# A change to a kernel

A Trainium2 kernel in raw Bass. Each change is traced through the code before it is run; then its result is given, and at the end why.

## The inputs

From the reference program:

~~~python
kernel_name = 'mk_gps_d1_gnn_r8_8fad8c'
~~~

The reference program's inputs, by name, type and shape:

~~~text
x: float32 [6250, 256]
src: int32 [200000]
dst: int32 [200000]
L0_gnn_W0: float32 [256, 256]
L0_gnn_att_src0: float32 [4, 64]
L0_gnn_att_dst0: float32 [4, 64]
L0_gnn_bias0: float32 [256]
L0_gnn_ln_g0: float32 [256]
L0_gnn_ln_b0: float32 [256]
L0_gnn_W1: float32 [256, 256]
L0_gnn_att_src1: float32 [4, 64]
L0_gnn_att_dst1: float32 [4, 64]
L0_gnn_bias1: float32 [256]
L0_gnn_ln_g1: float32 [256]
L0_gnn_ln_b1: float32 [256]
L0_gnn_W2: float32 [256, 256]
L0_gnn_att_src2: float32 [1, 256]
L0_gnn_att_dst2: float32 [1, 256]
L0_gnn_bias2: float32 [256]
L0_gnn_ln_g2: float32 [256]
L0_gnn_ln_b2: float32 [256]
L0_mix_Wqkv: float32 [768, 256]
L0_mix_ln1_g: float32 [256]
L0_mix_ln1_b: float32 [256]
L0_mix_W1: float32 [256, 256]
L0_mix_b1: float32 [256]
L0_mix_W2: float32 [256, 256]
L0_mix_b2: float32 [256]
L0_mix_ln2_g: float32 [256]
L0_mix_ln2_b: float32 [256]
L0_ffn_gamma: float32 [256]
L0_ffn_beta: float32 [256]
L0_ffn_Wr: float32 [256, 8]
L0_ffn_br: float32 [8]
L0_ffn_W1: float32 [8, 256, 512]
L0_ffn_b1: float32 [8, 512]
L0_ffn_W2: float32 [8, 512, 256]
L0_ffn_b2: float32 [8, 256]
~~~

## The kernel

This version passes the check below. Parts that the changes do not touch are left out, as marked.

~~~python
from contextlib import ExitStack
from itertools import zip_longest
import concourse.bass as bass
from concourse import mybir
F32 = mybir.dt.float32
BF16 = mybir.dt.bfloat16
I32 = mybir.dt.int32
ALU = mybir.AluOpType
ACT = mybir.ActivationFunctionType
AX = mybir.AxisListType
P = 128
N = 6250
# ... lines 13 to 17 left out
H = 4
D = C // H
RW = C + H
GE = 2 * P
GW = RW + H
TG = -(-E // GE)
WG = 10
WS = 2 * WG
NW = -(-(TG + NB - 1) // WG)
NG = NW * WG
# ... lines 28 to 33 left out
RING = 4
# ... lines 35 to 49 left out
class Phase:
# ... lines 51 to 62 left out
    def ps(self, name, shape, dt=F32):
        return self.ctx.enter_context(self.nc.psum_tensor(f"{self.name}_{name}", shape, dt))
# ... lines 65 to 69 left out
def prepare_walk(nc, src, dst, st, dr):
    pad_rows = TG + 1
    with Phase(nc, "walk") as ph:
# ... lines 73 to 88 left out
        wordF = ph.sb("wordF", [P, NW, WG])
        wordS = ph.sb("wordS", [P, NW])
        pow2 = ph.sb("pow2", [P, WG])
# ... lines 92 to 102 left out
        before = ph.sb("before", [1, 2], BF16)
        ps_row = ph.ps("ps_row", [P, 2, 512])
        ps_col = ph.ps("ps_col", [P, 512])
        ps_tr = ph.ps("ps_tr", [P, 4, 512])
# ... lines 107 to 182 left out
        def _(g):
# ... lines 184 to 187 left out
            g.iota(iota_g[:, :], [[1, GC * P]], base=0, channel_multiplier=0,
                   allow_small_or_imprecise_dtypes=True).then_inc(iotas, 1)
            g.iota(iota_gp[:, :], [[P, GC]], base=0, channel_multiplier=1,
                   allow_small_or_imprecise_dtypes=True).then_inc(iotas, 1)
            g.iota(st["iota"][:, :], [[1, P]], base=0, channel_multiplier=0,
# ... lines 193 to 197 left out
            g.iota(st["lane"][:, :], [[0, 1]], base=0, channel_multiplier=1,
# ... lines 199 to 203 left out
            g.iota(threshold[:, :], [[P, TC]], base=1, channel_multiplier=1,
# ... lines 205 to 217 left out
        def _(v):
            ch = Chain(v, dve)
            v.memset(ones[:, :], 1.0).then_inc(iotas, 1)
            for n in range(1, WG):
# ... lines 222 to 237 left out
            ch.link(v.tensor_scalar(blk[:, :], blk[:, :], float(NB - 1), float(P), ALU.min, ALU.mult))
# ... lines 239 to 243 left out
            rb = row_blk[:, 0:NG].rearrange("p (w g) -> p w g", g=WG)
            ch.add(v.tensor_copy(wordF[:, :, 0:1], rb[:, :, 0:1]))
            ch.link(v.tensor_tensor(wordF[:, :, 1:WG], rb[:, :, 1:WG], rb[:, :, 0:WG - 1], ALU.subtract))
            ch.link(v.tensor_tensor(wordF[:, :, 1:WG], wordF[:, :, 1:WG],
                                    pow2[:, 1:WG].unsqueeze(1).broadcast_to([P, NW, WG - 1]), ALU.mult))
# ... lines 249 to 265 left out
            v.tensor_scalar(lane[:, :, 0, :], last[:, :, :, :].rearrange("p c j e -> p (c j) e"), -BIG, None, ALU.mult
                            ).then_inc(lanes_ready, 1)
            for m, edge in ((1, 0), (2, P - 1)):
                v.tensor_tensor(lane[:, :, m, :], nodes, nodes[:, :, edge:edge + 1].broadcast_to([P, GC * 2, P]), ALU.is_equal
                                ).then_inc(same, 1)
            for m in (1, 2):
                v.wait_ge(same, m)
                v.tensor_scalar(lane[:, :, m, :], lane[:, :, m, :], 1.0, BIG, ALU.subtract, ALU.mult).then_inc(lanes_ready, 1)
# ... lines 274 to 315 left out
def broadcast_row(vec):
    return vec.rearrange("(a n) -> a n", a=1).broadcast_to([P, vec.shape[0]])
# ... lines 318 to 342 left out
def node_phase(nc, layer, st, io, dr):
    first, final = layer == 0, layer == 3
    acc, AD, own, terms = st["acc"], st["AD"], st["own"], st["terms"]
    with Phase(nc, f"node{layer}") as ph:
# ... lines 347 to 370 left out
        psA = [ph.ps(f"psA{k}", [P, 512]) for k in range(2)]
        psB = [ph.ps(f"psB{k}", [P, 512]) for k in range(2)]
        psW = ph.ps("psW", [P, 512])
        psS = ph.ps("psS", [P, 512])
# ... lines 375 to 403 left out
        def head_view(ap):
            return ap.rearrange("p (h f) -> p h f", h=H)[:, :, 0:D]
# ... lines 406 to 408 left out
        def _(sp):
# ... lines 410 to 412 left out
            if not final:
                sp.dma_start(W[:, :, :], W_dram.rearrange("(k p) o -> p k o", p=P)).then_inc(weights_in, 16)
                sp.wait_ge(att_clear, 1)
                for n, a in enumerate((a_src, a_dst)):
                    if heads == H:
                        for h in range(H):
                            o = (h * D) % P
                            sp.dma_start(att[o:o + D, h * D // P, n * H + h:n * H + h + 1],
# ... lines 421 to 467 left out
        def _(v):
            v.sem_inc(h_ready, 1)
            c0 = Chain(v, pre)
            if not final:
# ... lines 472 to 474 left out
                for k in range(2):
                    for n in range(2):
# ... lines 477 to 479 left out
                        else:
                            v.tensor_copy(by_head(Wx[:, k, 0:RW])[:, :, D], sc).then_inc(wx_ready, 1)
                    v.tensor_copy(head_view(Wx[:, k, 0:RW]), by_head(W[:, k, :])).then_inc(wx_ready, 1)
            if not first:
                sums = acc[:, :, 0:RW].rearrange("p b (h f) -> p b h f", h=H)[:, :, :, D]
                c0.add(v.tensor_tensor(tu[:, :, :], own[:, :, :], AD[:, :, :], ALU.add))
                c0.link(v.tensor_scalar(zr[:, :, :], sums, 0.5, 1.0, ALU.is_ge, ALU.subtract))
                c0.add(v.scalar_tensor_tensor(out=lr[:, :, :], in0=tu[:, :, :], scalar=SLOPE, in1=tu[:, :, :],
                                              op0=ALU.mult, op1=ALU.max))
                c0.link(v.scalar_tensor_tensor(out=most[:, :, :], in0=zr[:, :, :], scalar=BIG, in1=acc[:, :, RW:GW],
                                               op0=ALU.mult, op1=ALU.add))
# ... lines 491 to 494 left out
                c0.link(v.tensor_tensor(zr[:, :, :], sums, es[:, 1, :, :], ALU.mult))
# ... lines 496 to 498 left out
                for k in range(2):
                    c0.add(v.tensor_tensor(es[:, k, :, :], es[:, k, :, :], zr[:, :, :], ALU.mult))
# ... lines 501 to 504 left out
            def gather_in(i, slot, last):
# ... lines 506 to 510 left out
                else:
                    o = O[:, slot, :]
                    oh = by_head(o)
                    a = acc[:, bass.ds(b, 1), 0:RW].rearrange("p a (h f) -> p (a h) f", h=H)[:, :, 0:D]
                    e, z = (es[:, k, bass.ds(b, 1), :].rearrange("p a h -> p (a h)").unsqueeze(2).broadcast_to([P, H, D])
                            for k in range(2))
                    ch.add(v.tensor_tensor(oh, head_view(rows[:, slot, :]), e, ALU.mult))
                    yield
                    ch.add(v.tensor_tensor(a, a, z, ALU.mult))
# ... lines 520 to 532 left out
            def finish(i, slot, last):
# ... lines 534 to 545 left out
                if first:
                    v.tensor_scalar(hn, o, mv[:, slot, 0:1], rstd[:, slot, :], ALU.subtract, ALU.mult).then_inc(h_ready, 1)
                else:
                    ch.add(v.scalar_tensor_tensor(out=o, in0=o, scalar=mv[:, slot, 0:1], in1=vecs[:, 1, :],
                                                  op0=ALU.subtract, op1=ALU.mult))
                    yield
                    ch.wait()
                    ch.add(v.scalar_tensor_tensor(out=o, in0=o, scalar=rstd[:, slot, :], in1=vecs[:, 2, :],
                                                  op0=ALU.mult, op1=ALU.add))
# ... lines 555 to 577 left out
                v.wait_ge(ext_ready, NB + 2)
                c0.link(v.tensor_copy(terms[:, :, :, 0], AD[:, :, :]))
                c0.link(v.tensor_tensor(tu[:, :, :], AD[:, :, :], terms[:, :, :, 0], ALU.subtract))
                c0.link(v.tensor_copy(terms[:, :, :, 1], tu[:, :, :]))
                c0.link(v.tensor_tensor(terms[:, :, :, 2], tu[:, :, :], terms[:, :, :, 1], ALU.subtract))
        @block.scalar
        def _(a):
            a.wait_ge(consts, 1 + first)
            if not final:
                for s in (hT_ready, ext_ready):
                    a.sem_inc(s, 2)
            if not first:
                a.wait_ge(pre, 7)
                a.activation(es[:, :, :, :].rearrange("p k b h -> p (k b h)"), gaps[:, :, :, :].rearrange("p k b h -> p (k b h)"),
                             ACT.Exp).then_inc(es_ready, 1)
            def std(slot, b):
                a.wait_ge(stats_ready, b + 1)
                a.activation(sd[:, slot, :], mv[:, slot, 1:2], ACT.Sqrt, bias=eps[:, :]).then_inc(sd_ready, 1)
            std(0, 0)
            def step(i, slot, last):
                b = TILE_RING * i + slot
                if not last:
                    std((slot + 1) % TILE_RING, b + 1)
                if final:
                    return
                a.wait_ge(turned, b + 3)
                a.wait_ge(projected, b + 1)
                a.activation(hT[:, slot, :, :].rearrange("p a b -> p (a b)"), psA[slot % 2][:, 0:C], ACT.Copy).then_inc(hT_ready, 1)
                if slot or not is_zero(i):
                    extend(i - (slot == 0), (slot - 1) % TILE_RING)
            def extend(i, slot):
                b = TILE_RING * i + slot
                a.wait_ge(projected, b + 3)
                if not is_zero(i):
                    a.wait_ge(ext_out[slot], 16 * i)
                scores = by_head(psB[slot % 2][:, 0:RW])[:, :, D]
                a.activation(AD[:, bass.ds(b, 1), :].rearrange("p a h -> p (a h)"), psB[slot % 2][:, RW:RW + H], ACT.Copy)
                a.activation(own[:, bass.ds(b, 1), :].rearrange("p a h -> p (a h)"), scores, ACT.Copy)
                a.activation(ext[:, slot, :], psB[slot % 2][:, 0:RW], ACT.Copy).then_inc(ext_ready, 1)
            over_ring(a, step, peeled=2)
            if not final:
                extend(NB // TILE_RING, 0)
        @block.tensor
        def _(pe):
            if final:
                return
            pe.sem_inc(turned, 2)
            pe.sem_inc(projected, 2)
            pe.wait_ge(weights_in, 16 * (1 + n_att))
            for k in range(2):
                for o in range(2):
                    mm = pe.transpose(psW[:, (o * 2 + k) * P:(o * 2 + k + 1) * P], W[:, k, o * P:(o + 1) * P], st["ident"][:, :])
            mm.then_inc(w_turned, 1)
            pe.wait_ge(wT_ready, 1)
            for k in range(2):
                for o in range(2):
                    mm = pe.matmul(psS[:, k * 2 * H:(k + 1) * 2 * H], WT[:, o, k * P:(k + 1) * P], att[:, o, :],
                                   start=(o == 0), stop=(o == 1))
            mm.then_inc(w_scored, 1)
            pe.wait_ge(wx_ready, 6)
            def step(i, slot, last):
                b = TILE_RING * i + slot
                pe.wait_ge(h_ready, b + 2)
                pe.wait_ge(hT_ready, b + 1)
                for k in range(2):
                    mm = pe.transpose(psA[slot % 2][:, k * P:(k + 1) * P], Hn[:, slot, k * P:(k + 1) * P], st["ident"][:, :])
                mm.then_inc(turned, 1)
                if slot or not is_zero(i):
                    project(b - 1, slot - 1)
            def project(b, slot):
                pe.wait_ge(hT_ready, b + 3)
                pe.wait_ge(ext_ready, b + 1)
                for k in range(2):
                    mm = pe.matmul(psB[slot % 2][:, 0:RW + H], hT[:, slot % TILE_RING, k, :], Wx[:, k, :], start=(k == 0), stop=(k == 1))
                mm.then_inc(projected, 1)
            over_ring(pe, step, peeled=2)
            project(NB - 1, 0)
def wait_past(eng, sem, count):
    if not isinstance(count, int) or count > 0:
        eng.wait_ge(sem, count)
# ... lines 658 to 664 stand in the diff
        G = [ph.sb(f"G{r}", [P, WS, GW]) for r in range(RING)]
        index = [ph.sb(f"index{r}", [P, WS], I32) for r in range(RING)]
        node = [ph.sb(f"node{r}", [P, WG, KEPT], BF16) for r in range(RING)]
        masks = ph.sb("masks", [P, RING, 1 + 3 * P], BF16)
        links = ph.sb("links", [P, RING, 2, WS], BF16)
        rels = ph.sb("rels", [P, WS * P], BF16)
        OHT = ph.sb("OHT", [P, WS, P], BF16)
        OH = ph.sb("OH", [P, WS, P])
        front = [ph.sb(f"front{r}", [P, P]) for r in range(RING)]
        alpha = [ph.sb(f"alpha{r}", [P, H, LANES]) for r in range(RING)]
        ad = ph.sb("ad", [P, H, WS])
        tu = ph.sb("tu", [P, H, WS])
        diff = ph.sb("diff", [P, H, WS])
        run = ph.sb("run", [P, P])
        seg = ph.sb("seg", [P, P])
        half = ph.sb("half", [P, P])
        greatest = ph.sb("greatest", [P, P])
        starts = ph.sb("starts", [P, LANES])
        ends = ph.sb("ends", [P, LANES])
        onto = ph.sb("onto", [P, 1 + WS])
        back = ph.sb("back", [P, LANES])
        left = ph.sb("left", [P, LANES])
        right = ph.sb("right", [P, LANES])
        leftT = ph.sb("leftT", [P, LANES])
        rightT = ph.sb("rightT", [P, LANES])
        drop = ph.sb("drop", [P, 1])
        dropped = ph.sb("dropped", [P, H])
        fade = ph.sb("fade", [P, H])
        ps_x = ph.ps("ps_x", [P, 512])
        ps_turn, ps_fade = ps_x[:, 0:P], ps_x[:, P:P + H]
        ps_m = ph.ps("ps_m", [P, 512])
# ... lines 696 to 701 stand in the diff
        masks_in = [ph.sem(f"masks_in{r}") for r in range(RING)]
        rels_in = ph.sem("rels_in")
        node_ready = ph.sem("node_ready")
        front_ready = ph.sem("front_ready")
        oht_ready = ph.sem("oht_ready")
        oh_ready = ph.sem("oh_ready")
        ad_spread = ph.sem("ad_spread")
        ad_ready = ph.sem("ad_ready")
        tu_ready = ph.sem("tu_ready")
        alpha_ready = ph.sem("alpha_ready")
        turned = ph.sem("turned")
        ran = ph.sem("ran")
        seg_ready = ph.sem("seg_ready")
        edges_turned = ph.sem("edges_turned")
        scanned = ph.sem("scanned")
        reach_ready = ph.sem("reach_ready")
        carried = ph.sem("carried")
        reach_turned = ph.sem("reach_turned")
        half_ready = ph.sem("half_ready")
        greatest_ready = ph.sem("greatest_ready")
        drop_ready = ph.sem("drop_ready")
        dropped_ready = ph.sem("dropped_ready")
        turned_back = ph.sem("turned_back")
        diff_ready = ph.sem("diff_ready")
        topped = ph.sem("topped")
        weights_ready = ph.sem("weights_ready")
        fade_spread = ph.sem("fade_spread")
        fade_ready = ph.sem("fade_ready")
        faded = ph.sem("faded")
        weighed = ph.sem("weighed")
        summed = ph.sem("summed")
        added = ph.sem("added")
        passed_pool = ph.sem("passed_pool")
        passed_sp = ph.sem("passed_sp")
# ... lines 736 to 741 stand in the diff
            rounds = (NW - ahead) // RING
            for w in range(-early, RING):
                step(w // RING, w % RING)
            with eng.Fori(1, rounds) as i:
                for n in range(RING):
                    step(i, n)
            for w in range(RING * rounds, NW):
                step(w // RING, w % RING)
        def later(i, n, k):
            return i + (n + k) // RING, (n + k) % RING
        def exists(i, n, k=0):
            return not isinstance(i, int) or 0 <= RING * i + n + k < NW
        def blocks_of(eng, w):
            word = eng.value_load(words[0:1, bass.ds(w, 1)], min_val=0, max_val=64 * 2 ** (WG - 1) - 1)
            b = eng.snap(word & 63)
            for g in range(WG):
                b = nc.s_assert_within(b, 0, NB - 1, skip_runtime_bounds_check_because=ROWS_SEEN)
                yield b
                if g < WG - 1:
                    b = eng.snap(b + ((word >> (6 + g)) & 1))
        @block.sync
        def _(sp):
            def load_masks(i, n):
                w = RING * i + n
                if not isinstance(w, int) or w >= RING:
                    wait_apart(sp, greatest_ready, w - RING + 1, passed_sp)
                for h in range(H):
                    sp.dma_start(masks[LANES * h:LANES * h + WS, n, 1:1 + 3 * P], dr["lanes"][bass.ds(w * WS, WS), :]
                                 ).then_inc(masks_in[n], 16)
                for h in range(H):
                    for k, row in ((0, LANES * h), (1, LANES * h + LANES - 1)):
                        sp.dma_start(links[row:row + 1, n, :, :], dr["links"][k:k + 1, :, bass.ds(w * WS, WS)]
                                     ).then_inc(masks_in[n], 16)
            def load_rels(i, n):
                w = RING * i + n
                if not isinstance(w, int) or w > 0:
                    wait_apart(sp, front_ready, w, passed_sp)
                    wait_apart(sp, oht_ready, 2 * w, passed_sp)
                sp.dma_start(rels[:, :], dr["rel"][bass.ds(w * WG, WG), :].rearrange("(a g) e -> a (g e)", a=1)
                             .broadcast_to([P, WS * P])).then_inc(rels_in, 16)
            load_rels(0, 0)
            sp.wait_ge(cleared, 2)
            for n in range(RING):
                load_masks(0, n)
            def step(i, n):
                if exists(i, n) and exists(i, n, RING):
                    load_masks(i + 1, n)
                if exists(i, n, RING):
                    load_rels(i + 1, n)
            over_windows(sp, step, RING, 3)
        @block.gpsimd
        def _(g):
            def step(i, n):
                w = RING * i + n
                g.wait_ge(index_ready, w + 1)
                for k in range(CHUNKS):
                    if not isinstance(i, int) or i > 0:
                        wait_apart(g, summed, WG * (w - RING) + 2 * k + 2, passed_pool)
                    for s in range(4 * k, 4 * k + 4):
                        g.indirect_dma_start(G[n][:, s, 0:RW], None, dr["rows"],
                                             bass.IndirectOffsetOnAxis(index[n][:, s:s + 1], 0)).then_inc(gathered[n], 16)
            over_windows(g, step, 0, 0)
        @block.scalar
        def _(a):
            def make_index(i, n):
                w = RING * i + n
                wait_past(a, gathered[n], 16 * WS * i)
                a.activation(index[n][:, :], srcT[:, bass.ds(w * WG, WG), :].rearrange("p g j -> p (g j)"), ACT.Copy
                             ).then_inc(index_ready, 1)
            def load_node(i, n):
                w = RING * i + n
                wait_past(a, ad_spread, w - RING + 1)
                for g, b in enumerate(blocks_of(a, w)):
                    ins = a.activation(node[n][:, g, :], terms[:, bass.ds(b, 1), :, :].rearrange("p a h k -> p (a h k)"), ACT.Copy)
                ins.then_inc(node_ready, 1)
# ... lines 817 to 822 stand in the diff
                a.wait_ge(fade_spread, w + 1)
                if exists(i, n, 1):
                    a.wait_ge(turned, w + 2)
                wait_past(a, faded, w)
                a.activation(fade[:, :], ps_fade, ACT.Exp).then_inc(fade_ready, 1)
            for n in range(RING):
                make_index(0, n)
            for n in range(RING):
                load_node(0, n)
            def step(i, n):
                if exists(i, n) and exists(i, n, RING):
                    make_index(i + 1, n)
                    load_node(i + 1, n)
                if exists(i, n, 1):
                    exponentials(*later(i, n, 1))
                    fades(*later(i, n, 1))
            over_windows(a, step, RING, 1)
        @block.tensor
        def _(pe):
            def spread_ad(i, n):
                w = RING * i + n
                pe.wait_ge(oht_ready, 2 * w + 2)
                pe.wait_ge(node_ready, w + 1)
                wait_past(pe, ad_ready, w)
                for s in range(WS):
                    mm = pe.matmul(ps_ad[:, s * KEPT:(s + 1) * KEPT], OHT[:, s, :], node[n][:, s // 2, :], start=True, stop=True)
                mm.then_inc(ad_spread, 1)
            def turn(i, n):
                w = RING * i + n
                pe.wait_ge(alpha_ready, w + 1)
                wait_past(pe, ran, w)
                wait_past(pe, fade_ready, w - 1)
                pe.transpose(ps_turn, alpha[n][:, :, :].rearrange("p h s -> p (h s)"), ident[:, :]).then_inc(turned, 1)
            def turn_back(i, n):
                w = RING * i + n
                pe.wait_ge(greatest_ready, w + 1)
                wait_past(pe, diff_ready, w)
                wait_past(pe, topped, w)
                pe.transpose(ps_back, greatest[:, :], ident[:, :]).then_inc(turned_back, 1)
            def spread_fade(i, n):
                w = RING * i + n
                pe.wait_ge(front_ready, w + 1)
                pe.wait_ge(dropped_ready, w + 1)
                wait_past(pe, fade_ready, w)
                wait_past(pe, ran, w + 1)
                pe.matmul(ps_fade, front[n][:, :], dropped[:, :], start=True, stop=True).then_inc(fade_spread, 1)
            def sums(i, n, groups):
                w = RING * i + n
                for g in groups:
                    if g == 0:
                        pe.wait_ge(topped, w + 1)
# ... lines 874 to 882 stand in the diff
                here = exists(i, n)
                if here:
                    sums(i, n, range(0, 1))
                if exists(i, n, 2):
                    spread_ad(*later(i, n, 2))
                if here:
                    sums(i, n, range(1, 5))
                if exists(i, n, 1):
                    turn_back(*later(i, n, 1))
                if here:
                    sums(i, n, range(5, 7))
                if exists(i, n, 1):
                    spread_fade(*later(i, n, 1))
                if exists(i, n, 2):
                    turn(*later(i, n, 2))
                if here:
                    sums(i, n, range(7, 10))
            over_windows(pe, step, 2, 2)
        @block.vector
        def _(v):
            v.memset(masks[:, :, :], 0.0).then_inc(cleared, 1)
            v.memset(links[:, :, :, :], 0.0).then_inc(cleared, 1)
            for n in range(RING):
                v.memset(alpha[n][:, :, :], 0.0).then_inc(cleared, 1)
            v.memset(onto[:, 0:1], -BIG).then_inc(cleared, 1)
# ... lines 908 to 919 stand in the diff
                    v.tensor_scalar(OHT[:, s, :].rearrange("p s e -> p (s e)"), rels[:, c * WG * P:(c + 1) * WG * P], lane[:, 0:1],
                                    None, ALU.is_equal).then_inc(oht_ready, 1)
            def sum_ad(i, n):
                w = RING * i + n
                v.wait_ge(ad_spread, w + 1)
                v.tensor_reduce(ad[:, :, :], ps_ad[:, 0:WS * KEPT].rearrange("p (s h k) -> p h s k", h=H, k=3), AX.X, ALU.add
                                ).then_inc(ad_ready, 1)
            def sum_scores(i, n):
                w = RING * i + n
                v.wait_ge(ad_ready, w + 1)
                v.wait_ge(gathered[n], 16 * WS * i + 16 * WS)
                v.tensor_tensor(tu[:, :, :], ad[:, :, :], scores(n), ALU.add).then_inc(tu_ready, 1)
            def leak(i, n):
                w = RING * i + n
                v.wait_ge(tu_ready, w + 1)
                v.scalar_tensor_tensor(out=alpha[n][:, :, 0:WS], in0=tu[:, :, :], scalar=SLOPE, in1=tu[:, :, :],
                                       op0=ALU.mult, op1=ALU.max).then_inc(alpha_ready, 1)
            def scan_on(i, n):
                w = RING * i + n
                v.wait_ge(turned, w + 1)
                v.wait_ge(masks_in[n], 16 * 3 * H * i + 16 * 3 * H)
                wait_past(v, fade_ready, w)
                v.tensor_tensor_scan(run[:, :], masks[:, n, 0:P], ps_turn, -BIG, ALU.add, ALU.max).then_inc(ran, 1)
            def scan_back(i, n):
                w = RING * i + n
                v.wait_ge(ran, w + 1)
                v.tensor_tensor_scan(seg[:, ::-1], masks[:, n, 1:1 + P][:, ::-1], run[:, ::-1], -BIG, ALU.add, ALU.max
                                     ).then_inc(seg_ready, 1)
            def turn_edges(i, n):
                w = RING * i + n
                v.wait_ge(seg_ready, w + 1)
                v.transpose(starts[:, :], seg[:, 0:LANES]).then_inc(edges_turned, 1)
                v.transpose(ends[:, :], seg[:, P - LANES:P]).then_inc(edges_turned, 1)
            def scan_lanes(i, n):
                w = RING * i + n
                v.wait_ge(edges_turned, 2 * w + 2)
                wait_past(v, carried, w)
                v.tensor_tensor_scan(onto[:, 1:1 + WS], links[:, n, 0, :], ends[:, 0:WS], onto[:, 0:1], ALU.add, ALU.max
                                     ).then_inc(scanned, 1)
                v.tensor_tensor_scan(back[:, 0:WS][:, ::-1], links[:, n, 0, :][:, ::-1], starts[:, 0:WS][:, ::-1], -BIG,
                                     ALU.add, ALU.max).then_inc(scanned, 1)
            def reach(i, n):
                w = RING * i + n
                v.wait_ge(scanned, 2 * w + 2)
                v.tensor_tensor(left[:, 0:WS], onto[:, 0:WS], links[:, n, 1, :], ALU.add).then_inc(reach_ready, 1)
                v.tensor_tensor(right[:, 0:WS], back[:, 1:1 + WS], links[:, n, 1, :], ALU.add).then_inc(reach_ready, 1)
            def turn_reach(i, n):
                w = RING * i + n
                v.wait_ge(reach_ready, 2 * w + 2)
                v.transpose(leftT[:, :], left[:, :]).then_inc(reach_turned, 1)
                v.transpose(rightT[:, :], right[:, :]).then_inc(reach_turned, 1)
                v.tensor_copy(onto[:, 0:1], onto[:, WS:WS + 1]).then_inc(carried, 1)
            def join_left(i, n):
                w = RING * i + n
                v.wait_ge(reach_turned, 2 * w + 2)
                v.scalar_tensor_tensor(out=half[:, :], in0=masks[:, n, 1 + P:1 + 2 * P], scalar=leftT[:, LANES - 1:LANES],
                                       in1=seg[:, :], op0=ALU.add, op1=ALU.max).then_inc(half_ready, 1)
            def join_right(i, n):
                w = RING * i + n
                v.wait_ge(half_ready, w + 1)
                wait_past(v, turned_back, w)
                v.scalar_tensor_tensor(out=greatest[:, :], in0=masks[:, n, 1 + 2 * P:1 + 3 * P], scalar=rightT[:, 0:1],
                                       in1=half[:, :], op0=ALU.add, op1=ALU.max).then_inc(greatest_ready, 1)
            def drops(i, n):
                w = RING * i + n
                v.wait_ge(greatest_ready, w + 1)
                v.tensor_tensor(drop[:, :], leftT[:, LANES - 1:LANES], greatest[:, 0:1], ALU.subtract).then_inc(drop_ready, 1)
            def place_drops(i, n):
                w = RING * i + n
                v.wait_ge(drop_ready, w + 1)
                wait_past(v, fade_spread, w)
                v.tensor_scalar(dropped[:, :], heads[:, :], drop[:, 0:1], -1e4, ALU.mult, ALU.max).then_inc(dropped_ready, 1)
# ... lines 992 to 998 stand in the diff
                last = lastT[:, bass.ds(w * WG, WG), :].rearrange("p g j -> p (g j)").unsqueeze(2).broadcast_to([P, WS, H])
                v.tensor_tensor(G[n][:, :, RW:GW], live(ps_back).rearrange("p h s -> p s h"), last, ALU.mult).then_inc(topped, 1)
            def onehots(i, n, k):
# ... lines 1002 to 1015 stand in the diff
                v.wait_ge(fade_ready, w + 1)
                wait_past(v, added, WG * w)
                a = acc[:, bass.ds(b, 1), 0:RW].rearrange("p a (h f) -> p (a h) f", h=H)
                v.tensor_tensor(a, a, fade[:, :].unsqueeze(2).broadcast_to([P, H, D + 1]), ALU.mult).then_inc(faded, 1)
            def add(i, n, g, b):
                w = RING * i + n
                v.wait_ge(summed, WG * w + g + 1)
                if g == 0:
                    v.wait_ge(faded, w + 1)
# ... lines 1025 to 1031 stand in the diff
                blocks = blocks_of(v, RING * i + n) if here else None
                if two:
                    sum_ad(*next2)
                if here:
                    b = next(blocks)
                    fade_sums(i, n, b)
                    add(i, n, 0, b)
                if two:
                    sum_scores(*next2)
                if here:
                    weigh(i, n, 2)
                if two:
                    leak(*next2)
                if here:
                    add(i, n, 1, next(blocks))
                    onehots(i, n, 4)
                    add(i, n, 2, next(blocks))
                if three:
                    turn_onehots(*next3)
                if here:
                    weigh(i, n, 3)
                    add(i, n, 3, next(blocks))
                if one:
                    onehots(*next1, 0)
                    differences(*next1)
                    tops(*next1)
                if here:
                    add(i, n, 4, next(blocks))
                    weigh(i, n, 4)
                    add(i, n, 5, next(blocks))
                if one:
                    onehots(*next1, 1)
                if two:
                    scan_on(*next2)
                if here:
                    add(i, n, 6, next(blocks))
                if two:
                    scan_back(*next2)
                if one:
                    weigh(*next1, 0)
                if two:
                    turn_edges(*next2)
                if here:
                    add(i, n, 7, next(blocks))
                if two:
                    scan_lanes(*next2)
                if one:
                    onehots(*next1, 2)
                if two:
                    reach(*next2)
                if here:
                    add(i, n, 8, next(blocks))
                if two:
                    turn_reach(*next2)
                if one:
                    weigh(*next1, 1)
                if two:
                    join_left(*next2)
                if here:
                    add(i, n, 9, next(blocks))
                if two:
                    join_right(*next2)
                if one:
                    onehots(*next1, 3)
                if two:
                    drops(*next2)
                    place_drops(*next2)
            over_windows(v, step, 3, 3)
            v.wait_ge(added, WG * NW)
def normalize_tiles(nc, name, buf, gain, offset):
    with Phase(nc, name) as ph:
        stats = ph.sb("stats", [P, NB, 6])
        mv = ph.sb("mv", [P, NB, 2])
        sd = ph.sb("sd", [P, NB])
        rstd = ph.sb("rstd", [P, NB])
        eps = ph.sb("eps", [P, 1])
        vecs = ph.sb("vecs", [P, 2, C])
        eps_set = ph.sem("eps_set")
        vecs_in = ph.sem("vecs_in")
        stats_done = ph.sem("stats_done")
# ... lines 1112 to 1131 left out
        def _(v):
# ... lines 1133 to 1140 left out
            if gain is None:
                for b in range(NB):
                    v.tensor_scalar(buf[:, b, :], buf[:, b, :], mv[:, b, 0:1], rstd[:, b:b + 1],
                                    ALU.subtract, ALU.mult).then_inc(scaled, 1)
            else:
                v.wait_ge(vecs_in, 32)
                for b in range(NB):
                    v.scalar_tensor_tensor(out=buf[:, b, :], in0=buf[:, b, :], scalar=mv[:, b, 0:1],
                                           in1=vecs[:, 0, :], op0=ALU.subtract, op1=ALU.mult).then_inc(centred, 1)
                v.wait_ge(centred, NB)
                for b in range(NB):
                    v.scalar_tensor_tensor(out=buf[:, b, :], in0=buf[:, b, :], scalar=rstd[:, b:b + 1],
                                           in1=vecs[:, 1, :], op0=ALU.mult, op1=ALU.add).then_inc(scaled, 1)
            v.wait_ge(scaled, NB)
def move_tiles(nc, name, to, of):
    with Phase(nc, name) as ph:
        moved = ph.sem("moved")
        cleared = ph.sem("cleared")
# ... lines 1159 to 1162 left out
        def _(v):
            if len(of.shape) == 2 and of.shape[0] == N:
                v.memset(to[:, NB - 1, :], 0.0).then_inc(cleared, 1)
        @block.sync
        def _(sp):
            if len(of.shape) == 2 and of.shape[0] == N:
                full = (NB - 1) * P
                sp.dma_start(to[:, 0:NB - 1, :], of[0:full, :].rearrange("(b p) c -> p b c", p=P)).then_inc(moved, 16)
                sp.wait_ge(cleared, 1)
# ... lines 1172 to 1179 left out
def turn_weights(nc, name, w_dram, out, ident):
    rows = w_dram.shape[0]
    with Phase(nc, name) as ph:
        w = ph.sb("w", [P, rows // P, C])
        ps = [ph.ps(f"ps{k}", [P, 512]) for k in range(2)]
# ... lines 1185 to 1192 left out
        def _(pe):
            pe.wait_ge(w_in, 16)
            for r in range(rows // P):
                if r >= 2:
                    pe.wait_ge(copied, r - 1)
                for k in range(2):
                    mm = pe.transpose(ps[r % 2][:, k * P:(k + 1) * P], w[:, r, k * P:(k + 1) * P], ident[:, :])
                mm.then_inc(turned, 1)
        @block.vector
        def _(v):
            for r in range(rows // P):
                v.wait_ge(turned, r + 1)
                v.tensor_copy(out[:, :, r * P:(r + 1) * P], ps[r % 2][:, 0:C].rearrange("p (k o) -> p k o", k=2)
# ... lines 1206 to 1215 left out
def turn_tile(pe, stage, half, ps, ident):
    for k in range(2):
        mm = pe.transpose(ps[:, k * P:(k + 1) * P], stage[:, half, k * P:(k + 1) * P], ident[:, :])
    return mm
def mix_keys(nc, st, XN, WT, KV, xslot):
    ident = st["ident"]
    VW = P + 2
    with Phase(nc, "keys") as ph:
# ... lines 1224 to 1229 left out
        psA = [ph.ps(f"psA{k}", [P, 512]) for k in range(2)]
        psK = [ph.ps(f"psK{k}", [P, 512]) for k in range(2)]
        psV = [ph.ps(f"psV{k}", [P, 512]) for k in range(2)]
# ... lines 1233 to 1242 left out
        cleared = ph.sem("cleared")
# ... lines 1244 to 1257 left out
        def _(g):
            g.memset(zeros[:, :], 0.0).then_inc(zeros_set, 1)
            g.memset(v1[:, :, :, P:VW], 1.0).then_inc(ones_set, 1)
            g.memset(KV[:, :, :], 0.0).then_inc(cleared, 1)
# ... lines 1262 to 1304 left out
        def _(a):
# ... lines 1306 to 1313 left out
            def step(i, half, last):
# ... lines 1315 to 1323 left out
                a.activation(ex[:, half, :], low[:, half, :], ACT.Exp).then_inc(ex_ready, 1)
            over_tiles(a, step)
        @block.vector
        def _(v):
# ... lines 1328 to 1340 left out
            v.wait_ge(cleared, 1)
# ... lines 1342 to 1347 left out
def mix_queries(nc, st, XN, WT, KV):
    ident = st["ident"]
    with Phase(nc, "queries") as ph:
# ... lines 1351 to 1357 left out
        psA = [ph.ps(f"psA{k}", [P, 512]) for k in range(2)]
        psQ = [ph.ps(f"psQ{k}", [P, 512]) for k in range(2)]
        psT = [ph.ps(f"psT{k}", [P, 512]) for k in range(2)]
# ... lines 1361 to 1409 left out
        def _(a):
# ... lines 1411 to 1416 left out
            def step(i, half, last):
# ... lines 1418 to 1422 left out
                a.activation(ex[:, half, :], low[:, half, :], ACT.Exp).then_inc(ex_ready, 1)
            over_tiles(a, step)
        @block.vector
        def _(v):
# ... lines 1427 to 1436 left out
            def result(b, half):
# ... lines 1438 to 1444 left out
                for g in range(2):
                    ins = v.tensor_tensor(t[:, half, g * P:(g + 1) * P].rearrange("p (h m) -> p h m", h=GH),
                                          r[:, g, 0:P].rearrange("p (h m) -> p h m", h=GH),
                                          d[:, g, :].unsqueeze(2).broadcast_to([P, GH, M_D]), ALU.mult)
# ... lines 1449 to 1461 left out
def mix_mlp(nc, st, io, XN, W1T, W2T):
    ident = st["ident"]
    with Phase(nc, "mlp") as ph:
# ... lines 1465 to 1470 left out
        psA = [ph.ps(f"psA{k}", [P, 512]) for k in range(2)]
        psH = [ph.ps(f"psH{k}", [P, 512]) for k in range(2)]
        psY = [ph.ps(f"psY{k}", [P, 512]) for k in range(2)]
# ... lines 1474 to 1481 left out
        added = ph.sem("added")
# ... lines 1483 to 1546 left out
        def _(v):
            v.sem_inc(biased, 2)
            v.sem_inc(added, 1)
            v.wait_ge(biases_in, 32)
            def step(i, half, last):
                b = 2 * i + half
                v.wait_ge(y_ready, b + 3)
                v.wait_ge(added, b + 1)
# ... lines 1555 to 1557 left out
                v.tensor_tensor(tile_of(XN, b), tile_of(XN, b), t[:, half, :], ALU.add).then_inc(added, 1)
            over_tiles(v, step)
            v.wait_ge(added, NB + 1)
# ... lines 1561 to 1564 left out
def route(nc, st, io, XN, W1, W2, b1, b2, wts, slots, owner, dr):
    ident, iota = st["ident"], st["iota"]
    with Phase(nc, "route") as ph:
# ... lines 1568 to 1594 left out
        psA = [ph.ps(f"psA{k}", [P, 512]) for k in range(2)]
        psL = [ph.ps(f"psL{k}", [P, 512]) for k in range(2)]
        psR = ph.ps("psR", [P, 512])
        psC = ph.ps("psC", [P, 512])
# ... lines 1599 to 1669 left out
        def _(a):
# ... lines 1671 to 1678 left out
            a.activation(w[:, :, 1], gap[:, :], ACT.Exp).then_inc(exp_ready, 1)
        @block.vector
        def _(v):
# ... lines 1682 to 1702 left out
            ch.link(v.tensor_tensor(w[:, :, 1], w[:, :, 1], den[:, :], ALU.mult))
            places = iota[:, 0:EX].unsqueeze(1).broadcast_to([P, NB, EX])
            for k in range(2):
                ch.add(v.tensor_tensor(pick[:, k, :, :], places, topf[:, :, k:k + 1].broadcast_to([P, NB, EX]), ALU.is_equal))
            ch.wait()
            v.wait_ge(shapes, 4)
            for k in range(2):
                ch.add(v.tensor_scalar(pick[:, k, NB - 1, :], pick[:, k, NB - 1, :], valid[:, :], None, ALU.mult))
# ... lines 1711 to 1719 left out
            ch.link(v.tensor_tensor_scan(flat[2], flat[0], flat[1], 0.0, ALU.mult, ALU.add))
# ... lines 1721 to 1724 left out
            ch.link(v.tensor_tensor_scan(ends[:, :], go_on[:, 0, 1:EX + 1], tilesF[:, :], 0.0, ALU.mult, ALU.add))
            ch.link(v.tensor_tensor(starts[:, :], ends[:, :], tilesF[:, :], ALU.subtract))
            ch.link(v.tensor_scalar(starts[:, :], starts[:, :], float(P), None, ALU.mult))
            ch.link(v.tensor_tensor(flat[3], flat[2], flat[1], ALU.subtract))
            ch.link(v.tensor_tensor(flat[3], flat[3], psR[:, 0:EX * NB], ALU.add))
            ch.link(v.tensor_tensor(place[:, :, :], place[:, :, :], starts[:, :].unsqueeze(2).broadcast_to([P, EX, NB]), ALU.add))
            for k in range(2):
                ch.link(v.tensor_tensor(pick[:, k, :, :], pick[:, k, :, :], place[:, :, :].rearrange("p e b -> p b e"), ALU.mult))
                ch.link(v.tensor_reduce(slotF[:, k, :], pick[:, k, :, :], AX.X, ALU.add))
                v.tensor_copy(slots[:, k, :], slotF[:, k, :]).then_inc(slots_ready, 1)
            ch.link(v.tensor_scalar(ownerF[:, :], iota[:, 0:NT], ends[:, 0:1], None, ALU.is_ge))
            for e in range(1, EX - 1):
                ch.link(v.scalar_tensor_tensor(out=ownerF[:, :], in0=iota[:, 0:NT], scalar=ends[:, e:e + 1], in1=ownerF[:, :],
                                               op0=ALU.is_ge, op1=ALU.add))
            ch.link(v.tensor_copy(owner[:, :], ownerF[:, :]))
def experts(nc, st, W1, W2, b1, b2, owner, dr):
    ident = st["ident"]
    with Phase(nc, "experts") as ph:
# ... lines 1743 to 1748 left out
        psX = [ph.ps(f"psX{k}", [P, 512]) for k in range(2)]
        psH = [ph.ps(f"psH{k}", [P, 512]) for k in range(2)]
        psT = [ph.ps(f"psT{k}", [P, 512]) for k in range(2)]
        psY = [ph.ps(f"psY{k}", [P, 512]) for k in range(2)]
# ... lines 1753 to 1888 left out
def combine(nc, wts, slots, dr, out):
    with Phase(nc, "combine") as ph:
# ... lines 1891 to 1908 left out
        def _(v):
            v.wait_ge(x2_in, 16)
            for b in range(NB):
                n = TAIL if b == NB - 1 else P
                v.wait_ge(gathered[b % TILE_RING], 32 * (b // TILE_RING + 1))
                for k in range(2):
                    if k == 1:
                        v.wait_ge(first, b + 1)
                    v.scalar_tensor_tensor(out=X2[0:n, b, :], in0=Y[0:n, b % TILE_RING, k, :], scalar=wts[0:n, b, k:k + 1],
                                           in1=X2[0:n, b, :], op0=ALU.mult, op1=ALU.add).then_inc(summed if k else first, 1)
# ... lines 1919 to 1926 left out
def build(nc, io, out):
# ... lines 1928 to 1935 left out
    with ExitStack() as ctx:
        def sb(name, shape, dt=F32):
            return ctx.enter_context(nc.sbuf_tensor(name, shape, dt))
        st = {"ident": sb("ident", [P, P]), "iota": sb("iota", [P, P]), "lane": sb("lane", [P, 1]), "heads": sb("heads", [P, H])}
        with ExitStack() as inner:
# ... lines 1941 to 1964 left out
            st["acc"] = sbi("acc", [P, NB, GW])
# ... lines 1966 to 2006 left out
~~~

## The check

Each version is built for the chip and then run in the instruction-level simulator with its race detector on. The run must end, and the outputs must be finite and agree with the reference within bounds. A version can fail by a data race, a semaphore race, a deadlock, NaN or inf, wrong values, a read of memory that it has not written, or a refusal by the build. The simulator fills memory that was never written with NaN and refuses most reads of bytes that still belong to an earlier tile.

## Change 1, to the kernel above

~~~diff
--- before.py
+++ after.py
@@ -658,7 +658,8 @@
 def edge_phase(nc, layer, st, dr):
     acc, terms, ident, iota, lane, heads = (st[n] for n in ("acc", "terms", "ident", "iota", "lane", "heads"))
     srcT, relT, lastT, words = (st[n] for n in ("srcT", "relT", "lastT", "words"))
-    BANKS = 5
+    BANKS = 3
+    BANK_OF = (0, 1, 2, 0, 1, 2, 0, 1, 2, 1)
     CHUNKS = WG // 2
     KEPT = 3 * H
     with Phase(nc, f"edges{layer}") as ph:
@@ -696,6 +697,8 @@
         ps_back = ps_m[:, 0:P]
         ps_ad = ph.ps("ps_ad", [P, 512])
         ps_o = [ph.ps(f"ps_o{k}", [P, 512]) for k in range(BANKS)]
+        ps_iota = ph.ps("ps_iota", [P, 512])[:, 0:P]
+        ps_w = ph.ps("ps_w", [P, 512])[:, 0:WS * H].rearrange("p (s h) -> p s h", h=H)
         cleared = ph.sem("cleared")
         index_ready = ph.sem("index_ready")
         gathered = [ph.sem(f"gathered{r}") for r in range(RING)]
@@ -736,6 +739,8 @@
         block = ph.block()
         def scores(n):
             return G[n][:, :, 0:RW].rearrange("p s (h f) -> p s h f", h=H)[:, :, :, D].rearrange("p s h -> p h s")
+        def since_bank(g):
+            return next(d for d in range(1, WG + 1) if BANK_OF[(g - d) % WG] == BANK_OF[g])
         def live(ap):
             return ap.rearrange("p (h s) -> p h s", h=H)[:, :, 0:WS]
         def over_windows(eng, step, ahead, early):
@@ -817,6 +822,8 @@
             def exponentials(i, n):
                 w = RING * i + n
                 a.wait_ge(diff_ready, w + 1)
+                wait_past(a, weighed, CHUNKS * w)
+                a.activation(ps_w.rearrange("p s h -> p h s"), diff[:, :, :], ACT.Exp).then_inc(weights_ready, 1)
                 a.activation(scores(n), diff[:, :, :], ACT.Exp).then_inc(weights_ready, 1)
             def fades(i, n):
                 w = RING * i + n
@@ -874,9 +881,9 @@
                     if g % 2 == 0:
                         pe.wait_ge(oh_ready, CHUNKS * w + g // 2 + 1)
                         pe.wait_ge(weighed, CHUNKS * w + g // 2 + 1)
-                    wait_past(pe, added, WG * w + g + 1 - BANKS)
+                    wait_past(pe, added, WG * w + g + 1 - since_bank(g))
                     for j in range(2):
-                        mm = pe.matmul(ps_o[g % BANKS][:, 0:GW], OH[:, 2 * g + j, :], G[n][:, 2 * g + j, :],
+                        mm = pe.matmul(ps_o[BANK_OF[g]][:, 0:GW], OH[:, 2 * g + j, :], G[n][:, 2 * g + j, :],
                                        start=(j == 0), stop=(j == 1))
                     mm.then_inc(summed, 1)
             def step(i, n):
@@ -908,12 +915,13 @@
             v.memset(back[:, :], -BIG).then_inc(cleared, 1)
             v.memset(left[:, :], 0.0).then_inc(cleared, 1)
             v.memset(right[:, :], 0.0).then_inc(cleared, 1)
-            v.wait_ge(cleared, 2 + RING + 4)
+            v.tensor_copy(ps_iota, iota[:, :]).then_inc(cleared, 1)
+            v.wait_ge(cleared, 2 + RING + 5)
             def turn_onehots(i, n):
                 w = RING * i + n
                 v.wait_ge(rels_in, 16 * w + 16)
                 wait_past(v, fade_spread, w - RING + 1)
-                v.tensor_scalar(front[n][:, :], iota[:, :], rels[:, 0:1], None, ALU.is_equal).then_inc(front_ready, 1)
+                v.tensor_scalar(front[n][:, :], ps_iota, rels[:, 0:1], None, ALU.is_equal).then_inc(front_ready, 1)
                 wait_past(v, ad_spread, w)
                 for c in range(2):
                     s = slice(c * WG, (c + 1) * WG)
@@ -992,7 +1000,7 @@
             def differences(i, n):
                 w = RING * i + n
                 v.wait_ge(turned_back, w + 1)
-                wait_past(v, weights_ready, w)
+                wait_past(v, weights_ready, 2 * w)
                 v.tensor_tensor(diff[:, :, :], alpha[n][:, :, 0:WS], live(ps_back), ALU.subtract).then_inc(diff_ready, 1)
             def tops(i, n):
                 w = RING * i + n
@@ -1002,14 +1010,14 @@
                 w = RING * i + n
                 wait_past(v, summed, WG * (w - 1) + 2 * k + 2)
                 rel = relT[:, bass.ds(w * WG + 2 * k, 2), :].rearrange("p g j -> p (g j)")
-                v.tensor_tensor(OH[:, 4 * k:4 * k + 4, :], iota[:, :].unsqueeze(1).broadcast_to([P, 4, P]),
+                v.tensor_tensor(OH[:, 4 * k:4 * k + 4, :], ps_iota.unsqueeze(1).broadcast_to([P, 4, P]),
                                 rel.unsqueeze(2).broadcast_to([P, 4, P]), ALU.is_equal).then_inc(oh_ready, 1)
             def weigh(i, n, k):
                 w = RING * i + n
                 if k == 0:
-                    v.wait_ge(weights_ready, w + 1)
+                    v.wait_ge(weights_ready, 2 * w + 2)
                 g4 = G[n][:, 4 * k:4 * k + 4, 0:RW].rearrange("p s (h f) -> p s h f", h=H)
-                v.tensor_tensor(g4[:, :, :, 0:D], g4[:, :, :, 0:D], g4[:, :, :, D:D + 1].broadcast_to([P, 4, H, D]), ALU.mult
+                v.tensor_tensor(g4[:, :, :, 0:D], g4[:, :, :, 0:D], ps_w[:, 4 * k:4 * k + 4, :].unsqueeze(3).broadcast_to([P, 4, H, D]), ALU.mult
                                 ).then_inc(weighed, 1)
             def fade_sums(i, n, b):
                 w = RING * i + n
@@ -1025,7 +1033,7 @@
                 else:
                     v.wait_ge(added, WG * w + g)
                 a = acc[:, bass.ds(b, 1), :].rearrange("p a c -> p (a c)")
-                v.tensor_tensor(a, a, ps_o[g % BANKS][:, 0:GW], ALU.add).then_inc(added, 1)
+                v.tensor_tensor(a, a, ps_o[BANK_OF[g]][:, 0:GW], ALU.add).then_inc(added, 1)
             def step(i, n):
                 here, one, two, three = (exists(i, n, k) for k in range(4))
                 next1, next2, next3 = (later(i, n, k) for k in range(1, 4))
~~~

### Trace

1. The diff in order.
   - `BANKS` goes from 5 to 3, and `BANK_OF = (0,1,2,0,1,2,0,1,2,1)` is added.
   - Two PSUM tensors are added: `ps_iota` (128 columns used) and `ps_w` (80 columns, viewed p s h).
   - `since_bank(g)` gives the distance back to the last user of the same bank.
   - `exponentials` gains a wait on `weighed` and a ScalarE Exp into `ps_w`, and each Exp increments `weights_ready`.
   - `sums` uses `since_bank` and `BANK_OF`.
   - A copy iota -> `ps_iota` joins the `cleared` count, now 2+RING+5.
   - `turn_onehots` and `onehots` read `ps_iota`.
   - `differences` waits for `weights_ready` 2w, and `weigh` chunk 0 waits for 2w+2 and reads `ps_w`.
   - `add` reads `ps_o[BANK_OF[g]]`.

2. PSUM space. Each tensor is [P, 512] fp32, one 2 KiB bank. The tensors are `ps_x`, `ps_m`, `ps_ad`, three `ps_o`, `ps_iota` and `ps_w`: 8 banks of 8. The old version had 3+5=8. It fits exactly, and no two tensors share a bank.

3. `since_bank` by hand.
   - g=0: looking back at 9(1), 8(2), 7(1), 6(0) gives 4.
   - g=1: 0(0), 9(1) gives 2.
   - g=2: 1, 0, 9(1), 8(2) gives 4.
   - g=3 to 8 give 3.
   - g=9: 8(2), 7(1) gives 2.
   
   The waits on `added` are therefore 10w-3, 10w, 10w-1, 10w+1, ..., 10w+6, 10w+8. The previous user of bank 0 before group 0 is group 6 of window w-1, whose add makes the count 10(w-1)+7 = 10w-3. Before group 1 it is group 9, count 10w. Before group 2 it is group 8, count 10w-1. Before group 9 it is group 7, count 10w+8. Each wait is exact. At w=0 the first three are -3, 0 and -1, which `wait_past` skips, and those banks are fresh. Writer and reader use the same `BANK_OF[g]`, and `start=(j == 0)` restarts each group in its own bank.

4. Do the tighter banks make a cycle between TensorE and VectorE? In step w:
   - PE group 0 needs 10w-3 adds, already done in step w-1. `spread_ad(w+2)` follows and frees VectorE's `sum_ad`.
   - Group 1 needs all 10w adds. VectorE issued `add` 9 of w-1 in its previous step, and that add needs only group 9 of w-1, which PE issued earlier. Group 9 needs add 7, which VectorE issues before add 8 and add 9.
   - Group 3 needs add 0 and group 4 needs add 1. Both precede `differences(w+1)`, which waits on `turn_back` behind PE group 4.
   - Groups 5 and 6 need adds 2 and 3. Both precede `scan_on`, which waits on `turn(w+2)` behind group 6.
   - Group 7 needs add 4 and group 8 needs add 5, while VectorE's add 7 follows add 6.
   
   No wait points forward in VectorE's order past something it blocks.

5. Who writes `ps_w` before it is read? `exponentials` writes it first: `ps_w.rearrange("p s h -> p h s")` has shape [P,4,20], the same as `diff`. The two Exps are in order on one queue. The Trainium skill (ScalarE section of the PSUM page) allows 4-byte ScalarE writes there. `weigh` chunk 0 waits for 2w+2, so both Exps of window w have completed. Chunks 1 to 4 follow on VectorE behind that wait.

6. Can the next Exp overwrite `ps_w` under a reader, or collide in its bank? `wait_past(a, weighed, CHUNKS * w)` for window w+1 demands 5(w+1). VectorE's `weighed` increments run w chunk 2, 3, 4 in step w, then w+1 chunk 0 and 1. Count 5w+5 is chunk 4 of window w, the last reader. For w=0 the count is int 0 and is skipped, with no earlier reader. The next reader waits for both Exps. So ScalarE and VectorE never meet in that bank.

7. Does the new ScalarE wait hang anything? ScalarE in step w waits for `diff_ready` w+2 and `weighed` 5w+5.
   - `weigh(w,4)` stands after `add` 4. That add needs group 4, which needs `weighed` 5w+3 and `oh_ready` 5w+3, both earlier.
   - Before `weigh(w,4)` VectorE runs `differences(w+1)`, which needs `weights_ready` 2(w+1), from ScalarE's previous step.
   - `fades(w+1)` then runs. VectorE reaches `scan_on(w+2)`, needing `fade_ready` w+2, only after `weigh(w,4)`.
   - `fades` needs `turned` w+3, from PE after group 6. Group 6 needs add 3 and `weighed` 5w+4, given by `weigh(w,3)`.
   
   The chain closes. In the first trips, step -1 runs `differences(0)`, then Exps 0, `fades(0)`, then `weigh(0,0)` with value 2. The last window has no successor, and `exists` skips the calls.

8. `diff` reuse: `differences(w)` waits for 2w, that is both Exps of w-1. With one wait at w it would have been too early; here it is exact. The score column of G is still written by the second Exp, and PE reads it only after `weighed` of chunk 0, which stood behind 2w+2. The column D is no longer read by `weigh`, which writes columns 0:D only. `tops` writes RW:GW, disjoint.

9. `cleared`: masks 1, links 1, alpha 4, then onto, back, left, right 4, plus the copy 1 = 11, and 2+4+5 = 11. SyncE's wait for 2 is still met by the first two VectorE increments, which come from one FIFO engine. `ps_iota` is filled on all 128 columns from `iota`, whose writer sits in an earlier phase, and is read only after the wait. Only VectorE touches that bank.

10. Operand legality. The skill's PSUM page says a VectorE instruction may take at most one tensor input from PSUM, the second reading as zeros. `onehots` has `ps_iota` plus `rel` in SBUF. `weigh` has G plus `ps_w`. `front` has `ps_iota` plus a pointer scalar. All are within the rule. The `weigh` operand is [P,4,4] unsqueezed and broadcast to [P,4,H,D], the shape of `g4[:, :, :, 0:D]`, with the same number of dims as before. The values equal those in column D, since both Exps read the same `diff` in fp32.

11. Weighing. The riskiest new access is ScalarE's overwrite of the single `ps_w`, closed by the wait on `weighed` at 5w. Next is bank 1 shared by groups 9 and 1, closed by distance 2. Nothing remains open in the printed lines, so the forecast is that the version runs clean.

Verdict before the run: it passes the check (chance of passing: 93 in 100).

### Result

The version passed the check. It also gave the right result on a Trainium2 chip.

## Why change 1 passed

A near version failed with a data race:

~~~text
PsumBankConflict: PSUM bank conflict (core 0): DVE READ(edges0_ps_o0) and the earlier PE WRITE(edges0_ps_o0) both use PSUM bank 3, partitions 0-31, and nothing orders them: the earlier instruction is PE instruction #1496 and engine DVE is only synchronized with PE instructions through #1494.
Prior Instruction I-6664 :  PE Matmult out=[dt.float32@edges0_ps_o0_set:[[512, 128], [1, 264]]] in=[dt.float32@edges0_G1_set+264:[[5280, 128], [1, 264]], dt.float32@edges0_OH_set+128:[[2560, 128], [1, 128]]] start_tensor_calc=False stop_tensor_calc=True tile_size=(128, 128) tile_position=(0, 0)  update:S[edges0_summed]++1
[cut]
~~~

From that version to this one:

~~~diff
--- before.py
+++ after.py
@@ -660,4 +660,5 @@
     srcT, relT, lastT, words = (st[n] for n in ("srcT", "relT", "lastT", "words"))
     BANKS = 3
+    BANK_OF = (0, 1, 2, 0, 1, 2, 0, 1, 2, 1)
     CHUNKS = WG // 2
     KEPT = 3 * H
@@ -739,4 +740,6 @@
         def scores(n):
             return G[n][:, :, 0:RW].rearrange("p s (h f) -> p s h f", h=H)[:, :, :, D].rearrange("p s h -> p h s")
+        def since_bank(g):
+            return next(d for d in range(1, WG + 1) if BANK_OF[(g - d) % WG] == BANK_OF[g])
         def live(ap):
             return ap.rearrange("p (h s) -> p h s", h=H)[:, :, 0:WS]
@@ -879,7 +882,7 @@
                         pe.wait_ge(oh_ready, CHUNKS * w + g // 2 + 1)
                         pe.wait_ge(weighed, CHUNKS * w + g // 2 + 1)
-                    wait_past(pe, added, WG * w + g + 1 - BANKS)
+                    wait_past(pe, added, WG * w + g + 1 - since_bank(g))
                     for j in range(2):
-                        mm = pe.matmul(ps_o[g % BANKS][:, 0:GW], OH[:, 2 * g + j, :], G[n][:, 2 * g + j, :],
+                        mm = pe.matmul(ps_o[BANK_OF[g]][:, 0:GW], OH[:, 2 * g + j, :], G[n][:, 2 * g + j, :],
                                        start=(j == 0), stop=(j == 1))
                     mm.then_inc(summed, 1)
@@ -1031,5 +1034,5 @@
                     v.wait_ge(added, WG * w + g)
                 a = acc[:, bass.ds(b, 1), :].rearrange("p a c -> p (a c)")
-                v.tensor_tensor(a, a, ps_o[g % BANKS][:, 0:GW], ALU.add).then_inc(added, 1)
+                v.tensor_tensor(a, a, ps_o[BANK_OF[g]][:, 0:GW], ALU.add).then_inc(added, 1)
             def step(i, n):
                 here, one, two, three = (exists(i, n, k) for k in range(4))
~~~

The easiest place to break is the reuse of `ps_o` across windows. Ten groups do not divide evenly over three banks.

In the near version `g % BANKS` puts groups 9 and 0 both in bank index 0. Its wait `WG * w + g + 1 - BANKS` gives 10w-2 for group 0, which covers the adds only through group 7. The add of group 9 brings the count to 10w, so it may still be reading while PE writes group 0.

The message fits. The write reads `edges0_G1_set+264` and `edges0_OH_set+128`, which is index 1 of both, so g=0 and j=1. The DVE read of `edges0_ps_o0` is likely the add of group 9, as the message gives no group for it.

Here `BANK_OF` moves group 9 to index 1 and `since_bank` counts back to the real last user. Group 0 waits for 10w-3 (group 6), group 1 for 10w (group 9) and group 9 for 10w+8 (group 7).

The deciding rule, from the message and the PSUM page, is that two engines may not use one bank and quadrant unordered. The new `ps_w` is guarded by `wait_past(a, weighed, CHUNKS * w)` against its last reader, and by `2 * w + 2` before its first reader.

The trace in hindsight. The forecast was right. Step 3 decided it: it recomputed the distance for every group, wrap included, and found each wait exact. Step 4 showed that the tighter waits form no cycle, and steps 6 to 8 did the same for `ps_w` and `diff`. The pass settles that eight banks fit, at the build, and for the simulator that the waits close, and the chip run gave the right result. No step rested on a guess; the first write of `iota` lies in an earlier phase, as step 9 says.

To carry over. When a ring of PSUM banks shrinks to a count that does not divide the groups per window, find each group's last user of the same bank across the window boundary, and check that the wait reaches that user's read.
